# Two-layer graph transformer with segment-softmax edge attention and feed-forward blocks

A Trainium2 kernel in raw Bass, and a series of changes to it. Each change is traced through the code, then its result is given.

The kernel runs two graph-transformer layers over 26 blocks of 128 nodes and 26 groups of 16 edge tiles, with edges grouped by destination. In each layer the vector engine normalises blocks, PE projects them into `PS[2]` and `PS[3]`, and keys and values go to `kv_table`. The rounds then form logits from queries picked by one-hot matrices in `OHT`, run a segmented softmax with `tensor_tensor_scan`, and sum weighted values through one-hot matrices in `OH`. Layer 1 adds an edge term, which `edge_part` forms from `EA` and `We`. Each engine has its own stream, and counting semaphores order them; PE adds `START` to every semaphore in `counts`, and `done` adds the same offset to each wait.

## The inputs

The reference program's inputs, by name, type and shape:

~~~text
x: float32 [3125, 128]
src: int32 [53125]
dst: int32 [53125]
edge_attr_64: float32 [53125, 64]
L0_gnn_Wq: float32 [128, 128]
L0_gnn_bq: float32 [128]
L0_gnn_Wk: float32 [128, 128]
L0_gnn_bk: float32 [128]
L0_gnn_Wv: float32 [128, 128]
L0_gnn_bv: float32 [128]
L0_gnn_Wo: float32 [128, 128]
L0_gnn_bo: float32 [128]
L0_gnn_g1: float32 [128]
L0_gnn_b1: float32 [128]
L0_gnn_g2: float32 [128]
L0_gnn_b2: float32 [128]
L0_gnn_W1: float32 [128, 512]
L0_gnn_bf1: float32 [512]
L0_gnn_W2: float32 [512, 128]
L0_gnn_bf2: float32 [128]
L1_gnn_Wq: float32 [128, 128]
L1_gnn_bq: float32 [128]
L1_gnn_Wk: float32 [128, 128]
L1_gnn_bk: float32 [128]
L1_gnn_Wv: float32 [128, 128]
L1_gnn_bv: float32 [128]
L1_gnn_We: float32 [64, 128]
L1_gnn_Wskip: float32 [128, 128]
L1_gnn_bskip: float32 [128]
L1_gnn_g1: float32 [128]
L1_gnn_b1: float32 [128]
L1_gnn_g2: float32 [128]
L1_gnn_b2: float32 [128]
L1_gnn_Wf1: float32 [128, 512]
L1_gnn_bf1: float32 [512]
L1_gnn_Wf2: float32 [512, 128]
L1_gnn_bf2: float32 [128]
~~~

## The kernel

This version passes the check below. Parts that the changes do not touch are left out, as marked.

~~~python
from contextlib import ExitStack
import concourse.bass as bass
from concourse import mybir
F32 = mybir.dt.float32
BF16 = mybir.dt.bfloat16
I32 = mybir.dt.int32
U32 = mybir.dt.uint32
U8 = mybir.dt.uint8
ACT = mybir.ActivationFunctionType
ALU = mybir.AluOpType
AX = mybir.AxisListType
ENG = mybir.EngineType
ds = bass.ds
P = 128
N = 3125
E = 53125
D = 128
H = 8
C = D // H
FF = 512
ED = 64
NB = 26
NP = NB * P
J = 16
G = 26
T = J * G
EP = T * P
CH = G * P
TK = 4
TP = T // TK
BW = 10 * D
BIG = 3e38
START = 32
EPS = 1e-5
SLOTS = 3
ROW = 2 * (J + 1)
def build(nc, a, out):
    kv_table = nc.dram_tensor("kv_table", (NP, 2 * D), F32, kind="Internal").ap()
    rel_dram = nc.dram_tensor("rel_dram", (G, J * P), BF16, kind="Internal").ap()
    block_dram = nc.dram_tensor("block_dram", (G, J), I32, kind="Internal").ap()
    gate_dram = nc.dram_tensor("gate_dram", (G, ROW), F32, kind="Internal").ap()
    edge_gates = nc.dram_tensor("edge_gates", (J, 4, CH), U8, kind="Internal").ap()
    with ExitStack() as ctx:
        def sb(name, shape, dt=F32):
            return ctx.enter_context(nc.sbuf_tensor(name, shape, dt))
        def sem(name):
            return ctx.enter_context(nc.semaphore(name))
        X = sb("X", [P, NP])
        Y = sb("Y", [P, NP])
        QT = sb("QT", [P, NP + P])
        AGG = sb("AGG", [P, NP + P])
        KV = sb("KV", [P, SLOTS, J, 2 * D])
        OHT = sb("OHT", [P, 2, 2, 8 * P])
        OH = sb("OH", [P, J * P])
        REL = sb("REL", [P, J * P], BF16)
        PR = sb("PR", [P, 2, 512])
        EA = sb("EA", [ED, J * P])
        GATES = sb("GATES", [P, 4 * CH + 4], U8)
        FIRST, SAMER, LOOP1 = [GATES[:, n * CH:(n + 1) * CH] for n in range(3)]
        SAME = GATES[:, 3 * CH:4 * CH + 4]
        GA = sb("GA", [P, SLOTS, P + 1], BF16)
        GF = sb("GF", [P, SLOTS, P], BF16)
        minus_big = sb("minus_big", [P, 1])
        idx = sb("idx", [P, SLOTS, J], U32)
        rel_edge = sb("rel_edge", [P, T])
        block_row = sb("block_row", [1, T], I32)
# ... lines 67 to 73 left out
        dsel = sb("dsel", [P, J])
        ones = sb("ones", [1, P])
        ones3 = sb("ones3", [3, P], BF16)
        Wp = [sb("Wp0", [P, 3 * D]), sb("Wp1", [P, 4 * D])]
        BIAS = sb("BIAS", [3, BW], BF16)
        Bp = [BIAS[:, 0:3 * D], BIAS[:, 3 * D:7 * D]]
        bo = BIAS[:, 7 * D:8 * D]
        bf2 = [BIAS[:, (8 + l) * D:(9 + l) * D] for l in range(2)]
        Wo = sb("Wo", [P, D])
        We = sb("We", [ED, D])
        W1 = [sb(f"W1{l}", [P, FF]) for l in range(2)]
        W2 = [sb(f"W2{l}", [P, 4, D]) for l in range(2)]
        bf1 = [sb(f"bf1{l}", [P, 4]) for l in range(2)]
        gb = sb("gb", [P, 4])
        GB = sb("GB", [P, 4, D])
        MEAN = sb("MEAN", [P, NB])
        RS = sb("RS", [P, NB])
        SD = sb("SD", [P, NB])
        BN = sb("BN", [P, NB, 6])
        TMP = sb("TMP", [P, 768])
        Ls = sb("Ls", [P, P])
        FW = sb("FW", [P, P])
        MX = sb("MX", [P, P])
        DS = sb("DS", [P, P + 1])
        PT = sb("PT", [P, P + 1])
        PM = sb("PM", [P, P])
        SUG = sb("SUG", [P, P + 32])
        SU, gain = SUG[:, 0:P], SUG[:, P + 31:P + 32]
        ZB = sb("ZB", [P, P])
        AL = sb("AL", [P, P])
# ... lines 104 to 111 left out
        RCD = sb("RCD", [P, J])
        RCS = sb("RCS", [P, SLOTS, J])
        PC = sb("PC", [P, 4])
        PS = [ctx.enter_context(nc.psum_tensor(f"PS{b}", [P, 512], F32)) for b in range(8)]
        xn = [TMP[:, k * D:(k + 1) * D] for k in range(2)]
        hN = [TMP[:, 256 + k * D:256 + (k + 1) * D] for k in range(2)]
        hT = [TMP[:, 512 + k * P:512 + (k + 1) * P] for k in range(2)]
        kv_out = [KV[:, 0, k, :] for k in range(4)]
        gT = [KV[:, 1, 2 * k:2 * k + 2, :].rearrange("p a (b n) -> p (a b) n", b=2) for k in range(2)]
        kv_flat = KV[:, :, :, :].rearrange("p s j d -> p (s j d)")
        pr_flat = PR[:, :, :].rearrange("p a n -> p (a n)")
        bias_raw = OH[0:3, 0:BW]
        bias_hi = pr_flat[0:3, 0:448].bitcast(BF16)
        bias_mid = pr_flat[0:3, 448:896].bitcast(BF16)
        bias_lo = EA[0:3, 0:448].bitcast(BF16)
        bias_rest = EA[0:3, 448:448 + 896]
        dst_edge = OHT[:, 1, 1, 0:T].bitcast(I32)
        prep = kv_flat[:, 2 * J * 2 * D:3 * J * 2 * D]
        dst_first = prep[:, 0:T].bitcast(I32)
        dstC = prep[0:TP, 512:1026].bitcast(I32)
        srcC = prep[0:TP, 1026:1538].bitcast(I32)
        relC = prep[0:TP, 1538:1794].bitcast(BF16)
        blkC = prep[0:TP, 1794:1798].bitcast(I32)
        firstC, samerC, loopC, sameC = [prep[0:TP, 1798 + n * P:1798 + (n + 1) * P].bitcast(U8) for n in range(4)]
        countC = prep[0:TP, 2310:2822]
        passC = prep[0:TP, 2822:2826]
        seen_rows, pass_rows, own_seen = [prep[0:TP, 2832 + n * 420:2832 + n * 420 + T + 1] for n in range(3)]
        seenC = prep[0:TP, 4092:4096]
        own_tiles = Y[0:TP, 0:T]
        count_rows, same_rows = PS[4][0:TP, 0:T], PS[5][0:TP, 0:T]
        last_dst = EA[0:G, 1344:1360].bitcast(I32)
        prev_dst = EA[0:G, 1360:1376].bitcast(I32)
        same_tile = EA[0:G, 1376:1392]
        gate_rows = EA[0:G, 1392:1392 + ROW]
        tiles = lambda x: x.rearrange("p (k e) -> p k e", k=TK)
        slots = lambda x: x.rearrange("p (h j) -> p h j", j=J + 1)
        max_col, sum_col = max_before[:, 31:32], sum_before[:, 31:32]
        gain_at_d = PS[6][:, P:P + J]
        logits_t, alpha_t = PS[6][:, 0:P], PS[7][:, 0:P]
        S = {n: sem(n) for n in """x_loaded x2_loaded dst_loaded dste_loaded gates_in first_weights weights_loaded
            rel_stored block_loaded gate_stored edges_stored edges_loaded
            rel_loaded gate_loaded out_stored""".split()}
        counts = """consts_made rel_made gate_made prep_step kv_copied kv_free gates_made loops_step seen_step
            pool_go sp_go stat_step moment_step var_ready sd_ready rs_ready
            xn_ready tp_ready ht_ready proj_ready q_made x_kept
            ln_affine ln_last att_ready res_ready hidden_ready gelu_ready ffn_ready ffn_added
            shift_made out_made out2_made bias_made bias_step warmed x_summed x_shifted x_out batch_step
            oht_ready oht2_step oht2_ready qe_ready prod_done e_ready e_used l_ready lt_ready
            fwd_done bwd_done max_turned carry_row max_kept max_back shift_done d_ready exp_ready
            gain_done weight_done sum_done total_done sums_turned zrow_done sums_kept sums_back zin_done z_done inv_done
            alpha_done rc_done rcd_done at_ready rce_ready rcs_ready oh_ready pv_ready agg_ready
            pc_ready act_col count_turned ga_ready
            """.split()
        S.update((n, sem(n)) for n in counts)
        def values(row, at, n, engine, most):
            return nc.values_load_multi_w_load_instructions(row[0:1, ds(at, n)], engines=(engine,), min_val=0, max_val=most,
                                                               skip_runtime_bounds_check_because="they come from dst, which holds indices of nodes")[1]
        def pipelined(eng, *stages, slots=2, unroll=4):
            top = max(ahead for f, ahead in stages)
            def step(n, first, k):
                for f, ahead in stages:
                    if first is None or 0 <= first + ahead < NB:
                        f(n + ahead, (k + ahead) % slots)
# ... lines 175 to 182 left out
        def blocks(eng, f, first=0, end=NB, unroll=4):
            trips = (end - first) // unroll
            with eng.Fori(0, trips) as i:
                for k in range(unroll):
                    f(i * unroll + (first + k), (first + k) % 2)
            for n in range(first + unroll * trips, end):
                f(n, n % 2)
        def done(name, n):
            return S[name], n + START
# ... lines 192 to 209 left out
            def __init__(self, eng, name):
                self.eng, self.s, self.n = eng, S[name], 0
            def run(self, ins):
                ins.then_inc(self.s, 1)
                self.n += 1
                self.eng.wait_ge(self.s, self.n + START)
        block = ctx.enter_context(nc.Block())
        @block.sync
        def _(sp):
# ... lines 219 to 226 left out
            sp.dma_start(dst_edge, a["dst_edge"]).then_inc(S["dste_loaded"], 16)
            sp.dma_start(dst_first, row(a["dst_first"]).broadcast_to([P, T])).then_inc(S["dste_loaded"], 16)
            sp.dma_start(prev_dst, a["dst_ends"][0]).then_inc(S["gates_in"], 16)
            sp.dma_start(last_dst, a["dst_ends"][1]).then_inc(S["gates_in"], 16)
            sp.dma_start(first_row[:, :], row(a["dst_first"])).then_inc(S["block_loaded"], 16)
            sp.wait_ge(*done("rel_made", 2))
            sp.dma_start(flat(rel_dram).rearrange("(p n) -> p n", p=TP), relC).then_inc(S["rel_stored"], 16)
            sp.dma_start(flat(block_dram).rearrange("(p n) -> p n", p=TP), blkC).then_inc(S["rel_stored"], 16)
            sp.wait_ge(*done("gate_made", 3))
            sp.dma_start(gate_dram, gate_rows).then_inc(S["gate_stored"], 16)
            sp.wait_ge(*done("loops_step", 13))
            for n, gate in enumerate((firstC, samerC, loopC, sameC)):
                sp.dma_start(bass.AP(edge_gates.tensor, n * CH, [[P, G], [TK * 4 * CH, J // TK], [4 * CH, TK], [1, P]]),
# ... lines 240 to 246 left out
            for l in range(2):
                def store(n, k):
                    sp.wait_ge(*done("kv_copied", n + (l * NB + 1)))
                    sp.sem_inc(S["sp_go"], 1)
                    sp.dma_start(kv_table[ds(n * P, P), :], kv_out[k]).then_inc(kv_stored[k], 16)
                def stored(n, k):
                    sp.wait_ge(kv_stored[k], n * 4 + (16 - 4 * k + 16 * kv_uses[k] * l))
                    sp.sem_inc(S["kv_free"], 1)
                def indices(n, c, i=0):
                    s, u = c % SLOTS, i + (c // SLOTS + uses[c % SLOTS] * l)
                    if l or c >= SLOTS:
                        sp.wait_ge(gathered[s][1], u * 128)
                    sp.sem_inc(S["sp_go"], 1)
                    sp.dma_start(idx[:, s, :], a["src_batch"][ds(n, 1), :, :].rearrange("a p j -> (a p) j")).then_inc(idx_loaded[s], 16)
                def places(n):
                    sp.wait_ge(*done("oht_ready", n * 2 + 2 * G * l))
                    sp.wait_ge(*done("oht2_ready", n * 2 + 2 * G * l))
                    sp.sem_inc(S["sp_go"], 1)
                    sp.dma_start(REL[:, :], rel_dram[ds(n, 1), :].broadcast_to([P, J * P])).then_inc(S["rel_loaded"], 16)
                def row_gates(n):
                    sp.wait_ge(*done("carry_row", n + G * l))
                    sp.sem_inc(S["sp_go"], 1)
                    sp.dma_start(gates[:, :], gate_dram[ds(n, 1), :].broadcast_to([P, ROW])).then_inc(S["gate_loaded"], 16)
                def features(n, hh):
                    sp.wait_ge(*done("e_ready", n * 4 + (2 * hh - 2)))
                    sp.sem_inc(S["sp_go"], 1)
                    sp.dma_start(EA[:, hh * 8 * P:(hh + 1) * 8 * P], a["edge_batch"][ds(n, 1), :, hh * 8 * P:(hh + 1) * 8 * P]
                                 .rearrange("a p j -> (a p) j")).then_inc(ea_loaded[hh], 16)
                for n in range(SLOTS):
                    indices(n, n)
                places(0)
                row_gates(0)
                if l:
                    features(0, 0)
                    features(0, 1)
                pipelined(sp, (store, 2), (stored, 0), slots=4)
# ... lines 283 to 301 left out
            for b0, b1 in ((0, DVE_OUT // 2), (DVE_OUT, (DVE_OUT + full) // 2), (DVE_OUT // 2, DVE_OUT), ((DVE_OUT + full) // 2, full)):
                if b1 <= DVE_OUT:
                    sp.wait_ge(*done("out_made", b1))
                else:
                    sp.wait_ge(*done("out2_made", (NB if b1 == full else b1) - DVE_OUT))
                sp.dma_start(out[b0 * P:b1 * P, :].rearrange("(b p) d -> p b d", p=P),
                             Y[:, b0 * P:b1 * P].rearrange("p (b d) -> p b d", b=b1 - b0)).then_inc(S["out_stored"], 16)
            sp.dma_start(out[full * P:N, :], Y[0:N - full * P, full * P:(full + 1) * P]).then_inc(S["out_stored"], 16)
            sp.wait_ge(S["out_stored"], 80)
        @block.gpsimd
        def _(pool):
            g = nc.gpsimd
            g.memset(ones[:, :], 1.0).then_inc(S["consts_made"], 1)
            g.memset(ones3[:, :], 1.0).then_inc(S["consts_made"], 1)
            g.memset(one_col[:, :], 1.0).then_inc(S["consts_made"], 1)
            g.memset(ident[:, :], 0.0).then_inc(S["consts_made"], 1)
            g.memset(hsel[:, :], 1.0).then_inc(S["consts_made"], 1)
            g.memset(max_row[:, :], 0.0).then_inc(S["consts_made"], 1)
            g.memset(sum_rows[:, :], 0.0).then_inc(S["consts_made"], 1)
            g.memset(SUG[:, :], 0.0).then_inc(S["consts_made"], 1)
            g.memset(QT[:, NP:NP + P], 0.0).then_inc(S["consts_made"], 1)
            g.memset(minus_big[:, :], -BIG).then_inc(S["consts_made"], 1)
            pool.wait_ge(*done("consts_made", 10))
            g.affine_select(out=ident[:, :], in_=ident[:, :], compare_op=ALU.not_equal, fill=1.0,
                            base=0, pattern=[[-1, P]], channel_multiplier=1).then_inc(S["consts_made"], 1)
            by_head = hsel[:, :].rearrange("p (h c) -> p h c", h=H)
            g.affine_select(out=by_head, in_=by_head, compare_op=ALU.is_ge, fill=0.0,
                            base=0, pattern=[[-C, H], [0, C]], channel_multiplier=1).then_inc(S["consts_made"], 1)
            g.iota(iota_row[:, :], pattern=[[1, P]], base=0, channel_multiplier=0,
                   allow_small_or_imprecise_dtypes=True).then_inc(S["consts_made"], 1)
            g.iota(minus_part[:, :], pattern=[[-P, 2]], base=0, channel_multiplier=-1,
                   allow_small_or_imprecise_dtypes=True).then_inc(S["consts_made"], 1)
            g.iota(iota_part[:, :], pattern=[[P, 2]], base=0, channel_multiplier=1,
                   allow_small_or_imprecise_dtypes=True).then_inc(S["consts_made"], 1)
            pool.wait_ge(*done("consts_made", 12))
            g.affine_select(out=by_head, in_=by_head, compare_op=ALU.is_ge, fill=0.0,
                            base=C - 1, pattern=[[C, H], [0, C]], channel_multiplier=-1).then_inc(S["consts_made"], 1)
            g.memset(own_tiles, 1.0).then_inc(S["gates_made"], 1)
            g.memset(SAME[:, CH:CH + 4], 0).then_inc(S["gates_made"], 1)
            by_tile = own_tiles.rearrange("p (q k) -> p q k", k=TK)
            pool.wait_ge(*done("gates_made", 1))
            g.affine_select(out=by_tile, in_=by_tile, compare_op=ALU.is_equal, fill=0.0,
                            base=0, pattern=[[-1, TP], [0, TK]], channel_multiplier=1).then_inc(S["gates_made"], 1)
            g.memset(AGG[:, :], 0.0).then_inc(S["gates_made"], 1)
            pool.wait_ge(S["weights_loaded"], 16 * WEIGHTS)
            for l in range(2):
                if l:
                    def keep(n, k):
                        pool.wait_ge(*done("xn_ready", n + (2 * NB + 1)))
                        pool.sem_inc(S["pool_go"], 1)
                        g.tensor_copy(X[:, ds(n * P, P)], xn[k]).then_inc(S["x_kept"], 1)
                    blocks(pool, keep)
                for k in range(4):
# ... lines 355 to 369 left out
                if l:
                    x3 = X[:, :].rearrange("p (n d) -> p n d", n=NB)
                    g.tensor_tensor(x3, x3, GB[:, 3, :].unsqueeze(1).broadcast_to([P, NB, D]), ALU.add).then_inc(S["x_shifted"], 1)
                if l == 0:
                    def sum_residuals(n, k):
                        pool.wait_ge(*done("res_ready", n + 1))
                        at = ds(n * P, P)
                        pool.sem_inc(S["pool_go"], 1)
                        g.tensor_tensor(X[:, at], X[:, at], Y[:, at], ALU.add).then_inc(S["x_summed"], 1)
# ... lines 379 to 393 left out
                    def scale_last(n, k):
                        pool.wait_ge(*done("xn_ready", n + (4 * NB + 1)))
                        pool.wait_ge(*done("x_out", n - 1))
                        g.tensor_tensor(hN[k], xn[k], GB[:, 2, :], ALU.mult).then_inc(S["ln_last"], 1)
                    blocks(pool, scale_last)
        @block.scalar
        def _(act):
            sc = nc.scalar
            warmed = Steps(act, "warmed")
            def warm(function):
                warmed.run(sc.activation(cols[0:1, 7:8], ones[0:1, 0:1], function))
            def roots(n):
                warm(ACT.Sqrt)
                act.wait_ge(*done("var_ready", n))
                sc.activation(SD[:, :], RS[:, :], ACT.Sqrt).then_inc(S["sd_ready"], 1)
            def w(dst, src, name="weights_loaded"):
                act.dma_start(dst, src).then_inc(S[name], 16)
            row = lambda v: v.rearrange("(a n) -> a n", a=1)
            w(bias_raw[:, :], row(a["biases"]).broadcast_to([3, BW]), "first_weights")
            w(Wp[0][:, :], a["L0_qkv"], "first_weights")
            w(gb[:, :], a["L0_affine"], "first_weights")
            w(Wp[1][:, :], a["L1_qkvs"])
            w(Wo[:, :], a["L0_gnn_Wo"])
            w(We[:, :], a["L1_gnn_We"])
            for l, f in ((0, ""), (1, "f")):
                w(W1[l][:, :], a[f"L{l}_gnn_W{f}1"])
                w(W2[l][:, :, :], a[f"L{l}_gnn_W{f}2"].rearrange("(c k) n -> k c n", k=P))
                w(bf1[l][:, :], a[f"L{l}_bf1"])
            w(GB[:, :, :].rearrange("p a d -> p (a d)"), row(a["L1_affine"]).broadcast_to([P, 4 * D]))
            act.wait_ge(*done("consts_made", 16))
            act.wait_ge(S["first_weights"], 16 * FIRST_WEIGHTS)
            for l in range(2):
                if l == 0:
                    roots(1)
                def turned(n, k):
                    act.wait_ge(*done("tp_ready", n + (2 * NB * l + 1)))
                    act.wait_ge(*done("proj_ready", n + (NB * l - 1)))
                    if l == 0:
                        sc.activation(hT[k % 2], PS[k % 2][:, 0:P], ACT.Identity, bias=gb[:, 1:2], scale=gb[:, 0:1]).then_inc(S["ht_ready"], 1)
                    else:
                        sc.activation(hT[k % 2], PS[k % 2][:, 0:P], ACT.Copy).then_inc(S["ht_ready"], 1)
                def keys_values(n, k):
                    act.wait_ge(*done("q_made", n + (NB * l + 1)))
                    act.wait_ge(*done("kv_free", n + (NB * l - 3)))
                    sc.activation(kv_out[k], PS[2 + k % 2][:, D:3 * D], ACT.Copy).then_inc(S["kv_copied"], 1)
                pipelined(act, (turned, 2), (keys_values, 0), slots=4)
                def one_hots(n):
# ... lines 441 to 448 left out
                def add_up(n, c, q):
# ... lines 450 to 457 left out
                    for m in range(4):
                        at, j = first[q % 2 * 4 + m], 4 * q + m
                        act.wait_ge(*done("act_col", n * (2 * J) + (2 * T * l + 2 * j - 1)))
                        sc.activation(AGG[:, ds(at + 1, P - 1)], bank[:, m, 1:P], ACT.Copy).then_inc(S["act_col"], 1)
                        act.wait_ge(*done("act_col", n * (2 * J) + (2 * T * l + 2 * j)))
                        if m == 0:
# ... lines 464 to 466 left out
                def scale_at_d(n, c):
                    act.wait_ge(*done("rce_ready", n + (G * l + 1)))
                    act.wait_ge(*done("act_col", n * (2 * J) + (2 * T * l - 2 * J)))
                    sc.activation(RCS[:, c % SLOTS, :], gain_at_d, ACT.Copy).then_inc(S["rcs_ready"], 1)
                def exponentials(n):
                    act.wait_ge(*done("d_ready", n * 2 + (2 * G * l + 2)))
                    sc.activation(PT[:, :], DS[:, :], ACT.Exp).then_inc(S["exp_ready"], 1)
                def gates_of(n, c):
                    if l == 0 and c == 0:
                        act.wait_ge(S["edges_loaded"], 16 * H)
                    sc.activation(GA[:, c % SLOTS, :], SAME[:, ds(n * P, P + 1)], ACT.Identity, bias=minus_big[:, 0:1], scale=BIG)                        .then_inc(S["ga_ready"], 1)
                    sc.activation(GF[:, c % SLOTS, :], FIRST[:, ds(n * P, P)], ACT.Identity, bias=minus_big[:, 0:1], scale=BIG)                        .then_inc(S["ga_ready"], 1)
# ... lines 479 to 501 left out
                def gelus(n, k):
                    act.wait_ge(*done("hidden_ready", n + (NB * l + 1)))
                    act.wait_ge(*done("ffn_ready", n + (NB * l - 1)))
                    for c in range(4):
                        sc.activation(gT[k][:, c, :], PS[2 + k][:, c * P:(c + 1) * P], ACT.Gelu,
                                      bias=bf1[l][:, c:c + 1]).then_inc(S["gelu_ready"], 1)
# ... lines 508 to 516 left out
            def normalise_last(n, k):
                at, one = ds(n * P, P), ds(n, 1)
                sc.activation(Y[:, at], X[:, at], ACT.Identity, bias=SD[:, one], scale=RS[:, one]).then_inc(S["out2_made"], 1)
            blocks(act, normalise_last, first=DVE_OUT)
        @block.tensor
        def _(pe):
            te = nc.tensor
            for n in counts:
                pe.sem_inc(S[n], START)
            pe.wait_ge(*done("consts_made", 16))
            pe.wait_ge(*done("loops_step", 7))
            ends = tiles(countC)[:, :, P - 1]
            for k in range(TK):
                own = lambda x: x.rearrange("p (q k) -> p k q", k=TK)[:, k, :]
                te.matmul(own(count_rows), ends[:, k:k + 1].broadcast_to([TP, TP]), ident[0:TP, 0:TP], start=True, stop=True)
                last = te.matmul(own(same_rows), passC[:, k:k + 1].broadcast_to([TP, TP]), ident[0:TP, 0:TP], start=True, stop=True)
            last.then_inc(S["count_turned"], 1)
            pe.wait_ge(S["first_weights"], 16 * FIRST_WEIGHTS)
            pe.wait_ge(*done("bias_made", 1))
            for l in range(2):
                Wd = (3 + l) * D
                def turn(n, k):
                    pe.wait_ge(*done("xn_ready", n + (2 * NB * l + 1)))
                    pe.wait_ge(*done("ht_ready", n + (2 * NB * l - 1)))
                    te.transpose(PS[k][:, 0:P], xn[k], ident[:, :]).then_inc(S["tp_ready"], 1)
                def project(n, k):
                    pe.wait_ge(*done("ht_ready", n + (2 * NB * l + 1)))
                    pe.wait_ge(*done("kv_copied", n + (NB * l - 1)))
                    te.matmul(PS[2 + k][:, 0:Wd], ones3[:, :], Bp[l], start=True, stop=False)
                    te.matmul(PS[2 + k][:, 0:Wd], hT[k], Wp[l][:, :], start=False, stop=True).then_inc(S["proj_ready"], 1)
                pipelined(pe, (turn, 2), (project, 0))
                pe.wait_ge(S["block_loaded"], 32)
                pe.wait_ge(*done("q_made", NB * (l + 1)))
                pe.wait_ge(*done("kv_copied", NB * (l + 1)))
                pe.wait_ge(S["weights_loaded"], 16 * WEIGHTS)
                blks = [None] * 8
                def queries_of(n, q):
                    if q % 2 == 0:
                        blks[:] = values(block_row, n * J + 4 * q, 8, ENG.PE, NP - P)
                        pe.wait_ge(*done("oht2_ready" if q // 2 else "oht_ready", n * 2 + (2 * G * l + 2)))
                    pe.wait_ge(*done("prod_done", n * 4 + (4 * G * l + q - 1)))
                    for m in range(4):
                        blk = blks[q % 2 * 4 + m]
                        o = PS[q % 2][:, m * P:(m + 1) * P]
                        e0 = ((4 * q + m) % 8) * P
                        te.matmul(o, OHT[:, q // 2, 0, e0:e0 + P], QT[:, ds(blk, P)], start=True, stop=False)
                        last = te.matmul(o, OHT[:, q // 2, 1, e0:e0 + P], QT[:, ds(blk + P, P)], start=False, stop=True)
                    last.then_inc(S["qe_ready"], 1)
                def edge_part(n, q):
                    if q % 2 == 0:
                        pe.wait_ge(ea_loaded[q // 2], n * 16 + 16)
                    pe.wait_ge(*done("e_used", n * 4 + (q - 1)))
                    for m in range(4):
                        e0 = (4 * q + m) * P
                        last = te.matmul(PS[2 + q % 2][:, m * P:(m + 1) * P], EA[:, e0:e0 + P], We[:, :], start=True, stop=True)
                    last.then_inc(S["e_ready"], 1)
                def turn_logits(n):
                    pe.wait_ge(*done("l_ready", n * 4 + (4 * G * l + 4)))
                    pe.wait_ge(*done("rcs_ready", n + G * l))
                    te.transpose(logits_t, Ls[:, :], ident[:, :]).then_inc(S["lt_ready"], 1)
                def turn_alpha(n):
                    pe.wait_ge(*done("alpha_done", n + (G * l + 1)))
                    te.transpose(alpha_t, AL[:, :], ident[:, :]).then_inc(S["at_ready"], 1)
                def spread_gains(n):
                    pe.wait_ge(*done("rcd_done", n + (G * l + 1)))
                    te.matmul(gain_at_d, hsel[:, :], RCD[:, :], start=True, stop=True).then_inc(S["rce_ready"], 1)
                def add_up(n, c, q):
                    if q == 0:
# ... lines 585 to 587 left out
                    for m in range(4):
                        j = 4 * q + m
                        last = te.matmul(PS[4 + q % 2][:, m * P:(m + 1) * P], KV[:, c % SLOTS, j, D:2 * D],
                                         OH[:, j * P:(j + 1) * P], start=True, stop=True)
                    last.then_inc(S["agg_ready"], 1)
                def round(n, c, i=0, logits=True, soft=True, sums=True, more=True):
                    if sums:
                        add_up(n - 2, c - 2, 0)
# ... lines 596 to 645 left out
                def widen(n, k):
                    pe.wait_ge(*done("ht_ready", n + ((2 * l + 1) * NB + 1)))
                    pe.wait_ge(*done("gelu_ready", n * 4 + (4 * NB * l - 4)))
                    for c in range(4):
                        last = te.matmul(PS[2 + k][:, c * P:(c + 1) * P], W1[l][:, c * P:(c + 1) * P], hT[k], start=True, stop=True)
                    last.then_inc(S["hidden_ready"], 1)
# ... lines 652 to 662 left out
        def _(dve):
            v = nc.vector
            def scan(o, gate, data, init, op0, op1):
                return v.tensor_tensor_scan(o, gate, data, init, op0, op1)
            def block_stats(src, n):
                v.bn_stats(BN[:, ds(n, 1), :].rearrange("p a c -> p (a c)"), src[:, ds(n * P, P)]).then_inc(S["stat_step"], 1)
# ... lines 669 to 685 left out
            def normalise(o, src, n):
                return v.tensor_scalar(o, src[:, ds(n * P, P)], MEAN[:, ds(n, 1)], RS[:, ds(n, 1)], ALU.subtract, ALU.mult)
# ... lines 688 to 711 left out
            def split_biases(first, end):
                c, w = slice(first * D, end * D), (end - first) * D
                raw, parts = bias_raw[:, c], BIAS[:, c]
                hi, mid, lo, rest = bias_hi[:, 0:w], bias_mid[:, 0:w], bias_lo[:, 0:w], bias_rest[:, 0:w]
                bias.run(v.tensor_copy(hi, raw))
                bias.run(v.tensor_tensor(rest, raw, hi, ALU.subtract))
                bias.run(v.tensor_copy(mid, rest))
                bias.run(v.tensor_tensor(lo, rest, mid, ALU.subtract))
                bias.run(v.tensor_scalar(parts, hi, ident[0:3, 0:1], None, ALU.mult))
                bias.run(v.scalar_tensor_tensor(parts, mid, ident[0:3, 1:2], parts, ALU.mult, ALU.add))
                bias.run(v.scalar_tensor_tensor(parts, lo, ident[0:3, 2:3], parts, ALU.mult, ALU.add))
                dve.sem_inc(S["bias_made"], 1)
# ... lines 724 to 748 left out
            for l in range(2):
                def normal(n, k):
                    dve.wait_ge(*done("tp_ready", n + (2 * NB * l - 1)))
                    if l:
                        dve.wait_ge(*done("x_kept", n - 1))
                    normalise(xn[k], X, n).then_inc(S["xn_ready"], 1)
# ... lines 755 to 761 left out
                def one_hots1(n):
                    dve.wait_ge(S["rel_loaded"], n * 16 + (16 * G * l + 16))
                    dve.wait_ge(*done("qe_ready", n * 4 + (4 * G * l - 2)))
                    for nf in range(2):
                        yield v.tensor_scalar(OHT[:, 0, nf, :], REL[:, 0:8 * P], iota_part[:, nf:nf + 1], None,
                                              ALU.is_equal).then_inc(S["oht_ready"], 1)
# ... lines 768 to 790 left out
                def forward_max(n, c):
                    dve.wait_ge(*done("lt_ready", n + (G * l + 1)))
                    dve.wait_ge(*done("ga_ready", n * 2 + (2 * G * l + 2)))
                    scan(FW[:, :], GA[:, c % SLOTS, 0:P], logits_t, -BIG, ALU.add, ALU.max).then_inc(S["fwd_done"], 1)
                def backward_max(n, c):
                    dve.wait_ge(*done("fwd_done", n + (G * l + 1)))
                    scan(MX[:, ::-1], GA[:, c % SLOTS, 1:P + 1][:, ::-1], FW[:, ::-1], -BIG, ALU.add, ALU.max).then_inc(S["bwd_done"], 1)
                by_slot = lambda x: slots(x)[:, :, 1:J + 1]
                earlier = lambda x: slots(x)[:, :, 0:J]
                def turn_max(n):
                    dve.wait_ge(*done("fwd_done", n + (G * l + 1)))
                    dve.wait_ge(*done("max_kept", n + G * l))
                    v.transpose(by_slot(max_row[:, :]), FW[:, P - 32:P]).then_inc(S["max_turned"], 1)
                def carry_max(n):
                    dve.wait_ge(S["gate_loaded"], n * 16 + (16 * G * l + 16))
                    dve.wait_ge(*done("max_turned", n + (G * l + 1)))
                    scan(mrow[:, :], gates[:, :], max_row[:, :], 0.0, ALU.add, ALU.max).then_inc(S["carry_row"], 1)
                def max_back(n):
                    dve.wait_ge(*done("carry_row", n + (G * l + 1)))
                    v.transpose(max_before[:, :], earlier(mrow[:, :])).then_inc(S["max_back"], 1)
                    v.tensor_copy(slots(max_row[:, :])[:, :, 0], slots(mrow[:, :])[:, :, J]).then_inc(S["max_kept"], 1)
# ... lines 812 to 819 left out
                def segment_sums(n):
                    dve.wait_ge(*done("exp_ready", n + (G * l + 1)))
                    if l == 0:
                        v.scalar_tensor_tensor(PM[:, :], of(LOOP1, n), 1.0, PT[:, 0:P], ALU.add, ALU.mult).then_inc(S["weight_done"], 1)
                    v.tensor_tensor(gain, PT[:, P:P + 1], FIRST[:, ds(n * P + (P - 1), 1)], ALU.mult).then_inc(S["gain_done"], 1)
                    if l == 0:
                        dve.wait_ge(*done("weight_done", n + 1))
                    scan(SU, of(SAME, n), p_of[:, 0:P], 0.0, ALU.mult, ALU.add).then_inc(S["sum_done"], 1)
                def totals(n):
                    dve.wait_ge(*done("sum_done", n + (G * l + 1)))
                    scan(ZB[:, ::-1], of(SAMER, n), SUG[:, P - 1::-1], 0.0, ALU.mult, ALU.max).then_inc(S["total_done"], 1)
                def turn_sums(n):
                    dve.wait_ge(*done("sum_done", n + (G * l + 1)))
                    dve.wait_ge(*done("gain_done", n + (G * l + 1)))
                    dve.wait_ge(*done("sums_kept", n + G * l))
                    v.transpose(by_slot(sum_rows[:, :]), SUG[:, P - 32:P + 32]).then_inc(S["sums_turned"], 1)
                def carry_sum(n):
                    dve.wait_ge(*done("sums_turned", n + (G * l + 1)))
                    scan(zrow[:, :], sum_rows[:, ROW:2 * ROW], sum_rows[:, 0:ROW], 0.0, ALU.mult, ALU.add).then_inc(S["zrow_done"], 1)
                def sums_back(n):
                    dve.wait_ge(*done("zrow_done", n + (G * l + 1)))
                    v.transpose(sum_before[:, :], earlier(zrow[:, :])).then_inc(S["sums_back"], 1)
                    v.tensor_copy(slots(sum_rows[:, 0:ROW])[:, :, 0], slots(zrow[:, :])[:, :, J]).then_inc(S["sums_kept"], 1)
                def alphas(n):
                    dve.wait_ge(*done("sums_back", n + (G * l + 1)))
# ... lines 845 to 850 left out
                    dve.wait_ge(*done("inv_done", n + (G * l + 1)))
                    v.tensor_tensor(AL[:, :], p_of[:, 0:P], ZB[:, :], ALU.mult).then_inc(S["alpha_done"], 1)
                    v.scalar_tensor_tensor(cols[:, 3:4], FIRST[:, ds(n * P, 1)], cols[:, 2:3], ZB[:, 0:1], ALU.mult, ALU.mult).then_inc(S["rc_done"], 1)
                def gains(n):
                    dve.wait_ge(*done("rc_done", n + (G * l + 1)))
                    dve.wait_ge(*done("rce_ready", n + G * l))
                    v.tensor_scalar(RCD[:, :], dsel[:, :], cols[:, 3:4], None, ALU.mult).then_inc(S["rcd_done"], 1)
                def windows(n, hh):
                    if hh == 0:
                        dve.wait_ge(*done("agg_ready", n * 4 + 4 * G * l))
                    v.tensor_tensor(OH[:, hh * 8 * P:(hh + 1) * 8 * P].rearrange("p (m n) -> p m n", m=8),
                                    iota_row[:, :].unsqueeze(1).broadcast_to([P, 8, P]),
                                    rel_edge[:, ds(n * J + 8 * hh, 8)].unsqueeze(2).broadcast_to([P, 8, P]),
                                    ALU.is_equal).then_inc(S["oh_ready"], 1)
                def weigh(n, c, q):
                    if q == 0:
                        dve.wait_ge(*done("at_ready", n + (G * l + 1)))
                    v4 = KV[:, c % SLOTS, 4 * q:4 * q + 4, D:2 * D].rearrange("p m (h c) -> p m h c", h=H)
                    at = alpha_t.rearrange("p (h j) -> p j h", h=H)[:, 4 * q:4 * q + 4, :].unsqueeze(3).broadcast_to([P, 4, H, C])
                    v.tensor_tensor(v4, v4, at, ALU.mult).then_inc(S["pv_ready"], 1)
                def round(n, c, i=0, logits=True, soft=True, sums=True, more=True):
                    if logits:
                        add_edges(n, c, i, 0)
# ... lines 874 to 918 left out
                    if soft:
                        for q in range(4):
                            weigh(n - 1, c - 1, q)
                pipelined(dve, (normal, 3), (queries, 0))
                if l:
                    dve.wait_ge(*done("batch_step", NB))
                    dve.wait_ge(*done("x_kept", NB))
                if l == 0:
                    split_biases(3, 10)
                dve.wait_ge(S["rel_stored"], 32)
                for ins in one_hots1(0):
                    pass
                rounds(round, dve)
                def residual(n, k):
                    at = ds(n * P, P)
                    dve.wait_ge(*done("att_ready", n + (NB * l + 1)))
                    v.tensor_tensor(Y[:, at], PS[k][:, 0:P], (Y if l else X)[:, at], ALU.add).then_inc(S["res_ready"], 1)
                def residual_stats(n, k):
                    dve.wait_ge(*done("res_ready", n + (NB * l + 1)))
                    block_stats(Y, n)
                pipelined(dve, (residual, 1), (residual_stats, 0))
                inv_std(2 if l == 0 else 4)
                def normal2(n, k):
# ... lines 942 to 944 left out
                    else:
                        normalise(Y[:, ds(n * P, P)], Y, n).then_inc(S["xn_ready"], 1)
                def turned2(n, k):
                    dve.wait_ge(*done("tp_ready", n + ((2 * l + 1) * NB + 1)))
                    dve.wait_ge(*done("hidden_ready", n + (NB * l - 1)))
                    if l == 0:
                        v.tensor_scalar(hT[k], PS[k][:, 0:P], gb[:, 2:3], gb[:, 3:4], ALU.mult, ALU.add).then_inc(S["ht_ready"], 1)
                    else:
                        v.tensor_copy(hT[k], PS[k][:, 0:P]).then_inc(S["ht_ready"], 1)
                def add_ffn(n, k):
                    at = ds(n * P, P)
                    dve.wait_ge(*done("ffn_ready", n + (NB * l + 1)))
                    if l == 0:
                        dve.wait_ge(*done("x_summed", n + 1))
                        v.tensor_tensor(X[:, at], PS[4 + k][:, 0:P], X[:, at], ALU.add).then_inc(S["ffn_added"], 1)
                    else:
                        dve.wait_ge(*done("ln_affine", n * 3 + 3))
                        v.tensor_tensor(Y[:, at], PS[4 + k][:, 0:P], Y[:, at], ALU.add).then_inc(S["ffn_added"], 1)
                def ffn_stats(n, k):
                    dve.wait_ge(*done("ffn_added", n + (NB * l + 1)))
                    block_stats(Y if l else X, n)
# ... lines 966 to 968 left out
            def normal3(n, k):
                dve.wait_ge(*done("ln_last", n - 1))
                normalise(xn[k], Y, n).then_inc(S["xn_ready"], 1)
            def add_input(n, k):
                at = ds(n * P, P)
                dve.wait_ge(*done("ln_last", n + 1))
                v.tensor_tensor(X[:, at], X[:, at], hN[k], ALU.add).then_inc(S["x_out"], 1)
            def out_stats(n, k):
                dve.wait_ge(*done("x_out", n + 1))
                block_stats(X, n)
            pipelined(dve, (normal3, 3), (add_input, 1), (out_stats, 0))
            inv_std(6)
            v.scalar_tensor_tensor(SD[:, :], MEAN[:, :], -1.0, RS[:, :], ALU.mult, ALU.mult).then_inc(S["shift_made"], 1)
            blocks(dve, lambda n, k: normalise(Y[:, ds(n * P, P)], X, n).then_inc(S["out_made"], 1), end=DVE_OUT)
DVE_OUT = 14
FIRST_WEIGHTS = 3
WEIGHTS = 10
_SHAPED = ["L0_gnn_Wo", "L0_gnn_W1", "L0_gnn_W2", "L1_gnn_We", "L1_gnn_Wf1", "L1_gnn_Wf2"]
_BIASES = ["L0_gnn_bq", "L0_gnn_bk", "L0_gnn_bv", "L1_gnn_bq", "L1_gnn_bk", "L1_gnn_bv", "L1_gnn_bskip", "L0_gnn_bo",
           "L0_gnn_bf2", "L1_gnn_bf2"]
_AFFINE = ("g1", "b1", "g2", "b2")
def kernel(**inputs):
    import numpy as np
    import concourse.bacc as bacc
    from concourse.bass_utils import run_bass_kernel_spmd as run
    nc = bacc.Bacc("TRN2", target_bir_lowering=False, num_devices=1)
# ... lines 995 to 1003 left out
    edges[:E] = inputs["edge_attr_64"]
    arrays = {
        "x": x,
        "src": src,
        "dst": dst,
        "src_batch": np.ascontiguousarray(src.reshape(G, J, P).transpose(0, 2, 1)),
        "dst_edge": np.ascontiguousarray(dst[1:EP + 1].reshape(T, P).T),
        "dst_ends": np.stack([dst[0:EP:P].reshape(G, J), dst[P:EP + 1:P].reshape(G, J)]),
        "dst_first": np.ascontiguousarray(dst[1:EP + 1].reshape(T, P)[:, 0]),
        "edge_batch": np.ascontiguousarray(edges.reshape(G, J * P, ED).transpose(0, 2, 1)),
    }
    for name in _SHAPED:
        arrays[name] = np.ascontiguousarray(inputs[name])
    arrays["biases"] = np.concatenate([inputs[name] for name in _BIASES])
    arrays["L0_qkv"] = np.concatenate([inputs[f"L0_gnn_W{n}"] for n in ("q", "k", "v")], axis=1)
    arrays["L1_qkvs"] = np.concatenate([inputs[f"L1_gnn_W{n}"] for n in ("q", "k", "v", "skip")], axis=1)
    arrays["L0_affine"] = np.ascontiguousarray(np.stack([inputs[f"L0_gnn_{n}"] for n in _AFFINE], axis=1))
    arrays["L1_affine"] = np.concatenate([inputs[f"L1_gnn_{n}"] for n in _AFFINE])
    for l in range(2):
        arrays[f"L{l}_bf1"] = np.ascontiguousarray(np.reshape(inputs[f"L{l}_gnn_bf1"], (FF // P, P)).T)
    a = {}
    for name, v in arrays.items():
        dt = U32 if name == "src_batch" else mybir.dt.from_np(v.dtype)
        a[name] = nc.dram_tensor(f"in_{name}", v.shape, dt, kind="ExternalInput").ap()
    out = nc.dram_tensor("out_0", (N, D), F32, kind="ExternalOutput").ap()
# ... lines 1029 to 1032 left out
~~~

## The check

Each version is built for the chip and then run in the instruction-level simulator with its race detector on. The run must end, and the outputs must be finite and agree with the reference within bounds. A version can fail by a data race (a PSUM bank conflict among them), a semaphore race, a deadlock, NaN or inf, wrong values, a read of memory that it has not written, or a refusal by the build. The simulator fills memory that was never written with NaN and refuses most reads of bytes that still belong to an earlier tile.

## Change 1, to the kernel above

This one passes the check and is taken as given; a later change starts from it.

~~~diff
--- before.py
+++ after.py
@@ -147,11 +147,12 @@
         slots = lambda x: x.rearrange("p (h j) -> p h j", j=J + 1)
         max_col, sum_col = max_before[:, 31:32], sum_before[:, 31:32]
         gain_at_d = PS[6][:, P:P + J]
+        iota_psum = PS[2][:, 0:P]
         logits_t, alpha_t = PS[6][:, 0:P], PS[7][:, 0:P]
         S = {n: sem(n) for n in """x_loaded x2_loaded dst_loaded dste_loaded gates_in first_weights weights_loaded
             rel_stored block_loaded gate_stored edges_stored edges_loaded
             rel_loaded gate_loaded out_stored""".split()}
-        counts = """consts_made rel_made gate_made prep_step kv_copied kv_free gates_made loops_step seen_step
+        counts = """we_zeroed consts_made rel_made gate_made prep_step kv_copied kv_free gates_made loops_step seen_step iota_kept
             pool_go sp_go stat_step moment_step var_ready sd_ready rs_ready
             xn_ready tp_ready ht_ready proj_ready q_made x_kept
             ln_affine ln_last att_ready res_ready hidden_ready gelu_ready ffn_ready ffn_added
~~~

## Change 2, on top of change 1

~~~diff
--- before.py
+++ after.py
@@ -54,7 +54,7 @@
         OH = sb("OH", [P, J * P])
         REL = sb("REL", [P, J * P], BF16)
         PR = sb("PR", [P, 2, 512])
-        EA = sb("EA", [ED, J * P])
+        EA = sb("EA", [2 * ED, J // 2 * P])
         GATES = sb("GATES", [P, 4 * CH + 4], U8)
         FIRST, SAMER, LOOP1 = [GATES[:, n * CH:(n + 1) * CH] for n in range(3)]
         SAME = GATES[:, 3 * CH:4 * CH + 4]
@@ -80,7 +80,7 @@
         bo = BIAS[:, 7 * D:8 * D]
         bf2 = [BIAS[:, (8 + l) * D:(9 + l) * D] for l in range(2)]
         Wo = sb("Wo", [P, D])
-        We = sb("We", [ED, D])
+        We = sb("We", [2 * ED, 2 * D])
         W1 = [sb(f"W1{l}", [P, FF]) for l in range(2)]
         W2 = [sb(f"W2{l}", [P, 4, D]) for l in range(2)]
         bf1 = [sb(f"bf1{l}", [P, 4]) for l in range(2)]
@@ -123,8 +123,8 @@
         bias_raw = OH[0:3, 0:BW]
         bias_hi = pr_flat[0:3, 0:448].bitcast(BF16)
         bias_mid = pr_flat[0:3, 448:896].bitcast(BF16)
-        bias_lo = EA[0:3, 0:448].bitcast(BF16)
-        bias_rest = EA[0:3, 448:448 + 896]
+        bias_lo = Y[0:3, 512:960].bitcast(BF16)
+        bias_rest = Y[0:3, 960:960 + 896]
         dst_edge = OHT[:, 1, 1, 0:T].bitcast(I32)
         prep = kv_flat[:, 2 * J * 2 * D:3 * J * 2 * D]
         dst_first = prep[:, 0:T].bitcast(I32)
@@ -139,10 +139,10 @@
         seenC = prep[0:TP, 4092:4096]
         own_tiles = Y[0:TP, 0:T]
         count_rows, same_rows = PS[4][0:TP, 0:T], PS[5][0:TP, 0:T]
-        last_dst = EA[0:G, 1344:1360].bitcast(I32)
-        prev_dst = EA[0:G, 1360:1376].bitcast(I32)
-        same_tile = EA[0:G, 1376:1392]
-        gate_rows = EA[0:G, 1392:1392 + ROW]
+        last_dst = Y[0:G, 1900:1916].bitcast(I32)
+        prev_dst = Y[0:G, 1916:1932].bitcast(I32)
+        same_tile = Y[0:G, 1932:1948]
+        gate_rows = Y[0:G, 1948:1948 + ROW]
         tiles = lambda x: x.rearrange("p (k e) -> p k e", k=TK)
         slots = lambda x: x.rearrange("p (h j) -> p h j", j=J + 1)
         max_col, sum_col = max_before[:, 31:32], sum_before[:, 31:32]
@@ -271,7 +271,7 @@
                 def features(n, hh):
                     sp.wait_ge(*done("e_ready", n * 4 + (2 * hh - 2)))
                     sp.sem_inc(S["sp_go"], 1)
-                    sp.dma_start(EA[:, hh * 8 * P:(hh + 1) * 8 * P], a["edge_batch"][ds(n, 1), :, hh * 8 * P:(hh + 1) * 8 * P]
+                    sp.dma_start(EA[:, hh * 4 * P:(hh + 1) * 4 * P], a["edge_batch"][ds(n, 1), :, hh * 4 * P:(hh + 1) * 4 * P]
                                  .rearrange("a p j -> (a p) j")).then_inc(ea_loaded[hh], 16)
                 for n in range(SLOTS):
                     indices(n, n)
@@ -312,6 +312,7 @@
         @block.gpsimd
         def _(pool):
             g = nc.gpsimd
+            g.memset(We[:, :], 0.0).then_inc(S["we_zeroed"], 1)
             g.memset(ones[:, :], 1.0).then_inc(S["consts_made"], 1)
             g.memset(ones3[:, :], 1.0).then_inc(S["consts_made"], 1)
             g.memset(one_col[:, :], 1.0).then_inc(S["consts_made"], 1)
@@ -415,7 +416,9 @@
             w(gb[:, :], a["L0_affine"], "first_weights")
             w(Wp[1][:, :], a["L1_qkvs"])
             w(Wo[:, :], a["L0_gnn_Wo"])
-            w(We[:, :], a["L1_gnn_We"])
+            act.wait_ge(*done("we_zeroed", 1))
+            for b in range(2):
+                w(We[b * ED:(b + 1) * ED, b * D:(b + 1) * D], a["L1_gnn_We"])
             for l, f in ((0, ""), (1, "f")):
                 w(W1[l][:, :], a[f"L{l}_gnn_W{f}1"])
                 w(W2[l][:, :, :], a[f"L{l}_gnn_W{f}2"].rearrange("(c k) n -> k c n", k=P))
@@ -567,9 +570,9 @@
                     if q % 2 == 0:
                         pe.wait_ge(ea_loaded[q // 2], n * 16 + 16)
                     pe.wait_ge(*done("e_used", n * 4 + (q - 1)))
-                    for m in range(4):
-                        e0 = (4 * q + m) * P
-                        last = te.matmul(PS[2 + q % 2][:, m * P:(m + 1) * P], EA[:, e0:e0 + P], We[:, :], start=True, stop=True)
+                    for m in range(2):
+                        e0 = (2 * q + m) * P
+                        last = te.matmul(PS[2 + q % 2][:, 2 * m * D:2 * (m + 1) * D], EA[:, e0:e0 + P], We[:, :], start=True, stop=True)
                     last.then_inc(S["e_ready"], 1)
                 def turn_logits(n):
                     pe.wait_ge(*done("l_ready", n * 4 + (4 * G * l + 4)))
@@ -860,7 +863,7 @@
                     if hh == 0:
                         dve.wait_ge(*done("agg_ready", n * 4 + 4 * G * l))
                     v.tensor_tensor(OH[:, hh * 8 * P:(hh + 1) * 8 * P].rearrange("p (m n) -> p m n", m=8),
-                                    iota_row[:, :].unsqueeze(1).broadcast_to([P, 8, P]),
+                                    (iota_row if l else iota_psum)[:, :].unsqueeze(1).broadcast_to([P, 8, P]),
                                     rel_edge[:, ds(n * J + 8 * hh, 8)].unsqueeze(2).broadcast_to([P, 8, P]),
                                     ALU.is_equal).then_inc(S["oh_ready"], 1)
                 def weigh(n, c, q):
@@ -926,6 +929,9 @@
                     dve.wait_ge(*done("x_kept", NB))
                 if l == 0:
                     split_biases(3, 10)
+                    dve.wait_ge(*done("kv_copied", NB))
+                    v.tensor_copy(iota_psum, iota_row[:, :]).then_inc(S["iota_kept"], 1)
+                    dve.wait_ge(*done("iota_kept", 1))
                 dve.wait_ge(S["rel_stored"], 32)
                 for ins in one_hots1(0):
                     pass
@@ -983,7 +989,7 @@
             blocks(dve, lambda n, k: normalise(Y[:, ds(n * P, P)], X, n).then_inc(S["out_made"], 1), end=DVE_OUT)
 DVE_OUT = 14
 FIRST_WEIGHTS = 3
-WEIGHTS = 10
+WEIGHTS = 11
 _SHAPED = ["L0_gnn_Wo", "L0_gnn_W1", "L0_gnn_W2", "L1_gnn_We", "L1_gnn_Wf1", "L1_gnn_Wf2"]
 _BIASES = ["L0_gnn_bq", "L0_gnn_bk", "L0_gnn_bv", "L1_gnn_bq", "L1_gnn_bk", "L1_gnn_bv", "L1_gnn_bskip", "L0_gnn_bo",
            "L0_gnn_bf2", "L1_gnn_bf2"]
@@ -1011,7 +1017,7 @@
         "dst_edge": np.ascontiguousarray(dst[1:EP + 1].reshape(T, P).T),
         "dst_ends": np.stack([dst[0:EP:P].reshape(G, J), dst[P:EP + 1:P].reshape(G, J)]),
         "dst_first": np.ascontiguousarray(dst[1:EP + 1].reshape(T, P)[:, 0]),
-        "edge_batch": np.ascontiguousarray(edges.reshape(G, J * P, ED).transpose(0, 2, 1)),
+        "edge_batch": np.ascontiguousarray(edges.reshape(G, J // 2, 2, P, ED).transpose(0, 2, 4, 1, 3)).reshape(G, 2 * ED, J // 2 * P),
     }
     for name in _SHAPED:
         arrays[name] = np.ascontiguousarray(inputs[name])
~~~

The change packs edge tiles in pairs through a block-diagonal `We`, moves setup buffers from `EA` to `Y`, and has layer 0's `windows` read an iota copy in `PS[2]`. Two things are to be checked: whether nothing writes `iota_psum` between its copy and layer 0's last `windows`, and whether the new `edge_batch` order and `We` put each tile's product in the columns its consumer expects.

The copy follows `dve.wait_ge(*done("kv_copied", NB))`. All 26 `keys_values` reads are then done, each behind `q_made`, so the projection has left bank 2; `iota_kept` closes the copy. In layer 0's rounds `queries_of` uses banks 0 and 1, `add_up` 4 and 5, the turns 6 and 7. `edge_part` uses `PS[2 + q % 2]`, but serves layer 1: its waits carry no `G * l`, and `sp` starts `features` under `if l:`. `widen` writes bank 2 next, after `ht_ready` from `turned2`, which stands behind layer 0's `windows` on the vector engine's in-order queue. The iota values stand.

`edge_batch` puts tile 2·pair + b on partitions 64b to 64b + 63. `We` is zeroed, `we_zeroed` is waited for, and two DMAs fill its diagonal blocks; with them `weights_loaded` gets 11 DMAs, matching `WEIGHTS`. Pair 2q + m yields tiles 4q + 2m and 4q + 2m + 1 at columns 2m·128 and (2m + 1)·128, the same places as in the version it starts from. `features` half 0 brings columns 0 to 511, read by q = 0 and 1; half 1 serves q = 2 and 3.

Verdict: it passes the check.

Result: the version passed the check.

## Change 3, on top of change 2

~~~diff
--- before.py
+++ after.py
@@ -863,7 +863,7 @@
                     if hh == 0:
                         dve.wait_ge(*done("agg_ready", n * 4 + 4 * G * l))
                     v.tensor_tensor(OH[:, hh * 8 * P:(hh + 1) * 8 * P].rearrange("p (m n) -> p m n", m=8),
-                                    (iota_row if l else iota_psum)[:, :].unsqueeze(1).broadcast_to([P, 8, P]),
+                                    iota_row[:, :].unsqueeze(1).broadcast_to([P, 8, P]),
                                     rel_edge[:, ds(n * J + 8 * hh, 8)].unsqueeze(2).broadcast_to([P, 8, P]),
                                     ALU.is_equal).then_inc(S["oh_ready"], 1)
                 def weigh(n, c, q):
@@ -929,9 +929,6 @@
                     dve.wait_ge(*done("x_kept", NB))
                 if l == 0:
                     split_biases(3, 10)
-                    dve.wait_ge(*done("kv_copied", NB))
-                    v.tensor_copy(iota_psum, iota_row[:, :]).then_inc(S["iota_kept"], 1)
-                    dve.wait_ge(*done("iota_kept", 1))
                 dve.wait_ge(S["rel_stored"], 32)
                 for ins in one_hots1(0):
                     pass
~~~

The change makes `windows` read `iota_row` in both layers and removes the copy into `iota_psum` together with the waits on `kv_copied` and `iota_kept`. Two things are to be checked: whether `iota_row` is complete, and its completion waited for by the vector engine, before the first `windows`, and whether layer 0's rounds are correctly ordered after the projection without the removed `kv_copied` wait.

`g.iota(iota_row[:, :]` is the thirteenth of the 16 pool instructions that increment `consts_made`: ten memsets, three `affine_select` and three `iota`. PE waits for `done("consts_made", 16)`, which needs every one of them complete, before its first transpose. On the vector engine `pipelined(dve, (normal, 3), (queries, 0))` stands ahead of `rounds`, and `normal` for block 25 waits for `tp_ready` at 24, incremented by those transposes. The iota is complete behind a vector-engine wait before the first `windows`.

The removed `kv_copied` wait kept the copy off bank 2 while `keys_values` read it, and `iota_kept` ordered `windows` behind the copy. `windows` now reads SBUF alone. PE still waits for `q_made` and `kv_copied` at 26 before any `queries_of`, so `qe_ready`, `lt_ready` and `at_ready` reach the vector engine only after the projection. `one_hots1(0)` waits for `rel_loaded` and writes `OHT[:, 0, nf, :]`, which the projection does not use. `split_biases` reads `bias_raw` inside `OH`, and each `bias.run` waits for its own increment, so those reads end before `windows` writes `OH`.

Verdict: it passes the check.

Result: the version passed the check.

## Change 4, on top of change 2

~~~diff
--- before.py
+++ after.py
@@ -929,9 +929,6 @@
                     dve.wait_ge(*done("x_kept", NB))
                 if l == 0:
                     split_biases(3, 10)
-                    dve.wait_ge(*done("kv_copied", NB))
-                    v.tensor_copy(iota_psum, iota_row[:, :]).then_inc(S["iota_kept"], 1)
-                    dve.wait_ge(*done("iota_kept", 1))
                 dve.wait_ge(S["rel_stored"], 32)
                 for ins in one_hots1(0):
                     pass
~~~

The change removes the copy of `iota_row` into `iota_psum` and the waits on `kv_copied` and `iota_kept` around it, leaving `windows` as it was. Two things are to be checked: whether the vector engine's work after `split_biases` is correctly ordered without the `kv_copied` wait, and whether `PS[2][:, 0:P]` holds the iota values whenever layer 0's `windows` reads `iota_psum`.

After `split_biases` the vector engine waits for `rel_stored` and issues `one_hots1(0)`, which waits for `rel_loaded` and writes `OHT[:, 0, nf, :]`, no buffer of the projection. PE keeps its own waits for `q_made` and `kv_copied` at 26 ahead of `queries_of`, so the `qe_ready`, `lt_ready` and `at_ready` that the rounds wait for follow the projection. The work after `split_biases` does not need the removed wait.

`windows` in layer 0 still takes `iota_psum`, which is `PS[2][:, 0:P]`. The removed `tensor_copy` was what put the iota there. `project` writes bank 2 for even blocks, the last being block 24, with `Wd` = 384; columns 0 to 127 come from the query part of `L0_qkv`. Partition p therefore holds the query of row 24·128 + p of the padded nodes.

`windows` asks whether each of those 128 numbers equals the whole-number place in `rel_edge`. Real-valued query features do not match such places as 0 to 127 would, so the rows of `OH` no longer mark the destination and `add_up` loses the weighted values. Bank 2 was written, so everything stays finite, but layer 0's attention is wrong and so is `out`.

Verdict: it gives wrong values.

Result: the version gave wrong values.

~~~text
output 0 (3125, 128): relative error 8.834e-01 (under 2e-2 is asked for); farthest at (2491, 52): 3.72406268119812 for -2.5830869674682617
~~~
